# A change to a kernel

A Trainium2 kernel in raw Bass. Each change is traced through the code before it is run; then its result is given, and at the end why.

## The inputs

From the reference program:

~~~python
kernel_name = 'mk_sandwich_d1_jaxref_r8_2f93e9'
_drawn_inputs = setup_inputs
def setup_inputs(seed: int=0):
    np.random.seed(seed)
    _w = jnp.asarray
    def _L0_attn_setup():
        import math
        import jax, jax.numpy as jnp
        import numpy as np
        N_HEAD = 16
        key = jax.random.key(seed)
        k1, k2, k3, k4 = jax.random.split(key, 4)
        B, T, C, R = (4, 256, 128, 64)
        std = 0.02
        return {'hidden_states': jax.random.normal(k1, (B, T, C), dtype=jnp.float32), 'W_basis': jax.random.normal(k2, (R, C), dtype=jnp.float32) * std, 'W_v': jax.random.normal(k3, (C, C), dtype=jnp.float32) * std, 'b_v': jnp.zeros((C,), dtype=jnp.float32), 'W_o': jax.random.normal(k4, (C, C), dtype=jnp.float32) * std, 'b_o': jnp.zeros((C,), dtype=jnp.float32)}
    _L0_attn_in = _L0_attn_setup()
    def _L0_ffn_setup():
        import jax, jax.numpy as jnp
        import numpy as np
        D_IN, D_HID = (128, 512)
        def _ternary(key, shape):
            return jax.random.randint(key, shape, -1, 2).astype(jnp.float32)
        def _tlin(x, w, s):
            return jnp.einsum('bsi,oi->bso', x, w) * s
        key = jax.random.key(seed)
        ks = jax.random.split(key, 12)
        inv = lambda fan: 1.0 / np.sqrt(fan).astype(np.float32)
        return {'x': jax.random.normal(ks[0], (4, 256, D_IN), dtype=jnp.float32), 'w1_w': _ternary(ks[1], (D_HID, D_IN)), 'w1_s': jax.random.uniform(ks[2], (D_HID,), dtype=jnp.float32) * inv(D_IN), 'w2_w': _ternary(ks[3], (D_HID, D_IN)), 'w2_s': jax.random.uniform(ks[4], (D_HID,), dtype=jnp.float32) * inv(D_IN), 'h1_w': _ternary(ks[5], (D_HID, D_HID)), 'h1_s': jax.random.uniform(ks[6], (D_HID,), dtype=jnp.float32) * inv(D_HID), 'h2_w': _ternary(ks[7], (D_HID, D_HID)), 'h2_s': jax.random.uniform(ks[8], (D_HID,), dtype=jnp.float32) * inv(D_HID), 'w3_w': _ternary(ks[9], (D_IN, D_HID)), 'w3_s': jax.random.uniform(ks[10], (D_IN,), dtype=jnp.float32) * inv(D_HID)}
    _L0_ffn_in = _L0_ffn_setup()
    _d = {'L0_attn_hidden_states': _L0_attn_in['hidden_states'], 'L0_attn_W_basis': _L0_attn_in['W_basis'], 'L0_attn_W_v': _L0_attn_in['W_v'], 'L0_attn_b_v': _L0_attn_in['b_v'], 'L0_attn_W_o': _L0_attn_in['W_o'], 'L0_attn_b_o': _L0_attn_in['b_o'], 'L0_ffn_w1_w': _L0_ffn_in['w1_w'], 'L0_ffn_w1_s': _L0_ffn_in['w1_s'], 'L0_ffn_w2_w': _L0_ffn_in['w2_w'], 'L0_ffn_w2_s': _L0_ffn_in['w2_s'], 'L0_ffn_h1_w': _L0_ffn_in['h1_w'], 'L0_ffn_h1_s': _L0_ffn_in['h1_s'], 'L0_ffn_h2_w': _L0_ffn_in['h2_w'], 'L0_ffn_h2_s': _L0_ffn_in['h2_s'], 'L0_ffn_w3_w': _L0_ffn_in['w3_w'], 'L0_ffn_w3_s': _L0_ffn_in['w3_s']}
    _x0 = _d['L0_attn_hidden_states']
    _d['L0_attn_hidden_states'] = jax.random.normal(jax.random.fold_in(jax.random.key(seed), 1), (8, 1024, 128), dtype=_x0.dtype)
    del _x0
    return _d
def setup_inputs(seed=0):
    import zlib
    import numpy as np
    out = dict(_drawn_inputs(seed))
    spreads = {'L0_attn_b_v': (0.0, 0.1), 'L0_attn_b_o': (0.0, 0.1)}
    factors = {}
    for name, (base, spread) in spreads.items():
        noise = np.random.default_rng([zlib.crc32(name.encode()), seed]).standard_normal(out[name].shape)
        drawn = base * np.exp(spread * noise) if base else spread * noise
        out[name] = jnp.asarray(drawn.astype(out[name].dtype))
    for name, factor in factors.items():
        out[name] = (out[name] * factor).astype(out[name].dtype)
    return out
~~~

## The kernel

This version passes the check below. Parts that the changes do not touch are left out, as marked.

~~~python
from contextlib import ExitStack
import concourse.bass as bass
from concourse import mybir
F32 = mybir.dt.float32
F32R = mybir.dt.float32r
BF16 = mybir.dt.bfloat16
I32 = mybir.dt.int32
U32 = mybir.dt.uint32
ALU = mybir.AluOpType
ACT = mybir.ActivationFunctionType
AX_X = mybir.AxisListType.X
P = 128
BANK = 512
EPS = 1e-5
NEG = -3.0e38
def layer_kernel(nc, x, w_basis_dup_t, w_v, w_o_t, b_v, b_o, w_mlp_t, s_mlp, s_down, out):
    T = x.shape[1]
    B = x.shape[0]
    C = x.shape[2]
    R = w_basis_dup_t.shape[1] // 2
    HID = w_mlp_t.shape[1]
    KC = HID // P
    NT = T // P
    HALVES = T // BANK
    G = B * T // BANK
    GT = BANK // P
    SCALE = float(R) ** -0.5
    assert C == P and 2 * R == P and HALVES == 2 and B % 2 == 0
    half_tiles = [range(NT // 2), range(NT // 2, NT)]
    chunks = [(j, max(h * BANK, j * P), (h + 1) * BANK) for h in range(HALVES)
              for j in range((h + 1) * GT)]
    NCH = len(chunks)
    FIRST = GT
    diag_before = [sum(c[0] * P == c[1] for c in chunks[:n]) for n in range(NCH)]
    probs_at = [sum(c[2] - c[1] for c in chunks[:n]) for n in range(NCH)]
    probs_cols = sum(c[2] - c[1] for c in chunks)
    max_chunks = [(t, k, min(BANK, (t + 1) * P - k)) for t in range(NT)
                  for k in range(0, (t + 1) * P, BANK)]
    NMX = len(max_chunks)
    max_first = sum(c[0] < GT for c in max_chunks)
    OT = 2
    NG = NT // OT
    Q = 32
    QUADS = P // Q
    W1, W2, WH1, WH2, W3 = 0, 1, 2, 2 + KC, 2 + 2 * KC
    WK = W3 + 1
    w_at = [range(0, 2), range(2, 3), range(3, 5), range(5, 6), range(6, 8), range(8, 9), range(9, WK), range(0)]
    assert w_mlp_t.shape[0] == WK * P and KC * C == HID and len(w_at) == B
    with ExitStack() as ctx:
        def sb(name, shape, dt=F32, scope=ctx):
            return scope.enter_context(nc.sbuf_tensor(name, shape, dt))
        def sem(name):
            return ctx.enter_context(nc.semaphore(name))
        x_sb = sb("x_sb", [P, B * NT, C])
        w_hi = sb("w_hi", [P, WK, HID], F32R)
        w_lo = sb("w_lo", [P, WK, HID], F32R)
        scales = sb("scales", [P, 4, KC])
        s_down_col = sb("s_down_col", [P, 1])
        ident = sb("ident", [P, P])
        mask_own = sb("mask_own", [P, BANK], BF16)
        row_max_t = sb("row_max_t", [P, 32])
        max_junk = sb("max_junk", [P, 2, BANK], BF16)
        ones = sb("ones", [P, 2])
        lo_max = sb("lo_max", [P, 1])
        lo_flag = sb("lo_flag", [1, 1], I32)
        bn = sb("bn", [P, NT, 6])
        ln_mean = sb("ln_mean", [P, NT])
        ln_var = sb("ln_var", [P, NT])
        ln_rstd = sb("ln_rstd", [P, NT])
        ln_t = sb("ln_t", [P, NT])
        ln_bias = sb("ln_bias", [P, NT])
        post_bn = sb("post_bn", [P, NT, 6])
        post_v = sb("post_v", [P, NT])
        post_r2 = sb("post_r2", [P, NT])
        post_rstd = sb("post_rstd", [P, NT])
        post_t = sb("post_t", [P, NT])
        minus_half = sb("minus_half", [P, NT])
        o_sb = [sb(f"o_sb{p}", [P, NT, C + 1]) for p in range(2)]
        xn2 = sb("xn2", [P, GT, C])
        xt_hi = sb("xt_hi", [P, 1, BANK], F32R)
        xt_lo = sb("xt_lo", [P, 1, BANK], F32R)
        xn = [sb(f"xa{i}", [P, NT, C]) for i in range(3)]
# ... lines 83 to 85 left out
        with ExitStack() as one:
            w_raw = sb("w_raw", [P, WK, HID], F32, one)
            fold = sb("fold", [P, P], F32, one)
            w_basis = sb("w_basis", [P, P], F32, one)
            w_basis_x = sb("w_basis_x", [P, P], F32, one)
            w_v_sb = sb("w_v_sb", [P, P], F32, one)
            w_vx = sb("w_vx", [P, P], F32, one)
            w_o_sb = sb("w_o_sb", [P, P], F32, one)
            b_o_pad = sb("b_o_pad", [P, P], F32, one)
            w_mean = sb("w_mean", [P, 1], F32, one)
            xt = sb("xt", [P, T], F32, one)
            lat_hh = [sb(f"lat_hh{p}", [P, T], F32R, one) for p in range(2)]
            lat_hl = [sb(f"lat_hl{p}", [P, T], F32R, one) for p in range(2)]
            lat_l1 = [sb(f"lat_l1{p}", [R + 1, T], F32R, one) for p in range(2)]
            lat_hm = [sb(f"lat_hm{p}", [R + 1, T], F32R, one) for p in range(2)]
            row_max = sb("row_max", [P, 2, 32], F32, one)
            xb = sb("xb", [P, NT, C], F32, one)
        with ExitStack() as two:
            gate = sb("gate", [P, 2, BANK], F32, two)
            h1_full = sb("h1_full", [P, KC, BANK], F32, two)
            h2_full = sb("h2_full", [P, 2, BANK], F32, two)
            h1_hi = sb("h1_hi", [P, KC, BANK], F32R, two)
            h1_lo = sb("h1_lo", [P, KC, BANK], F32R, two)
            h2_hi = sb("h2_hi", [P, KC, BANK], F32R, two)
            h2_lo = sb("h2_lo", [P, KC, BANK], F32R, two)
            h3_full = sb("h3_full", [P, 2, BANK], F32, two)
# ... lines 112 to 115 left out
        with ExitStack() as one:
            ps = lambda name, shape: one.enter_context(nc.psum_tensor(name, shape, F32))
            ps_prep = ps("ps_prep", [P, 2, BANK])
            ps_max = ps("ps_max", [P, 2, BANK])
            ps_s = ps("ps_s", [P, 2, BANK])
            ps_yt = ps("ps_yt", [P, 2, BANK])
        with ExitStack() as two:
            ps = lambda name, shape: two.enter_context(nc.psum_tensor(name, shape, F32))
# ... lines 124 to 150 left out
        ln1_ready = sem("ln1_ready")
        xn_ready = sem("xn_ready")
        xn_dve_ready = sem("xn_dve_ready")
        t_done = sem("t_done")
        xt_ready = sem("xt_ready")
        lat_done = sem("lat_done")
        hh_ready = sem("hh_ready")
        hi_ready = sem("hi_ready")
        hm_ready = sem("hm_ready")
        lo_ready = sem("lo_ready")
        max_scores_done = sem("max_scores_done")
        max_ready = sem("max_ready")
        max_joined = sem("max_joined")
        max_row_done = sem("max_row_done")
        first_row_ready = sem("first_row_ready")
        max_row_ready = sem("max_row_ready")
        xb_ready = sem("xb_ready")
        xt_moved = [sem(f"xt_moved{h}") for h in range(HALVES)]
        scores_done = sem("scores_done")
        probs_ready = sem("probs_ready")
        diag_ready = sem("diag_ready")
        yt_done = sem("yt_done")
        yt_copied = sem("yt_copied")
        o_done = sem("o_done")
        o_ready = sem("o_ready")
        post_var = sem("post_var")
        post_ready = sem("post_ready")
# ... lines 178 to 205 left out
        class Steps:
            def __init__(self, eng, semaphore, base):
                self.eng, self.sem, self.value = eng, semaphore, base
            def then(self, ins):
                ins.then_inc(self.sem, 1)
                self.value = self.value + 1
                self.eng.wait_ge(self.sem, self.value)
# ... lines 213 to 222 left out
        AGGREGATE_STEPS = 2
        x_cols, y_cols = slice(0, GT), slice(GT, 2 * GT)
        BOTH_STEPS = 1 + AGGREGATE_STEPS
        def ln1_nth(b, h=1):
            return h + 1 if b == 0 else b + 2
        block = ctx.enter_context(nc.Block())
        @block.sync
        def _(sp):
            xr = x.rearrange("b (t p) c -> b p t c", p=P)
            for h in range(HALVES):
                s = half_tiles[h]
                sp.dma_start(x_sb[:, s.start:s.stop, :], xr[0, :, s.start:s.stop]).then_inc(x0_loaded[h], 16)
            sp.dma_start(w_basis[:], w_basis_dup_t).then_inc(w_basis_loaded, 16)
            for dst, src in ((w_v_sb[:], w_v), (w_o_sb[:], w_o_t), (w_vx[:, C - 1:C], b_v)):
                sp.dma_start(dst, src).then_inc(w_attn_loaded, 16)
            sp.wait_ge(pad_ready, 1)
            sp.dma_start(b_o_pad[C - 1:C, :], b_o).then_inc(w_attn_loaded, 16)
            for b in range(1, B):
                if b > 1:
                    sp.wait_ge(x_loaded, 16 * (b - 1))
                sp.dma_start(x_sb[:, bass.ts(b, NT), :], xr[b]).then_inc(x_loaded, 16)
                if b == 2:
                    sp.dma_start(w_raw[:], w_mlp_t.rearrange("(k p) n -> p k n", p=P)).then_inc(w_mlp_loaded, 16)
            def move_xt(b, h):
                sp.wait_ge(xb_ready, HALVES * (b - 2) + h + 1)
                sp.wait_ge(lat_done, HALVES * b)
                xt_blocks = xt[:, h * BANK:(h + 1) * BANK].rearrange("p (t k s) -> p t k s", k=QUADS, s=Q)
                for k in range(QUADS):
                    for c in range(QUADS):
                        sp.dma_start(xt_blocks[c * Q:(c + 1) * Q, :, k, :],
                                     xb[k * Q:(k + 1) * Q, h * GT:(h + 1) * GT, c * Q:(c + 1) * Q]
                                     ).then_inc(xt_moved[h], 16)
            def move_max_row(b):
                sp.wait_ge(max_joined, b + 1)
                row = lat_hm[b % 2][R:R + 1, :].bitcast(F32).rearrange("o (t k s) -> o t k s", k=QUADS, s=Q)
                for k in range(QUADS):
                    sp.dma_start(row[:, :, k, :], row_max_t[k * Q:k * Q + NT, :]).then_inc(max_row_ready, 16)
            for b in range(B - 1):
                if b + 2 < B:
                    move_xt(b + 2, 0)
                    move_xt(b + 2, 1)
                move_max_row(b + 1)
            sp.dma_start(scales[:], s_mlp).then_inc(s_loaded, 16)
            sp.dma_start(s_down_col[:], s_down).then_inc(s_loaded, 16)
            outr = out.rearrange("b (h t p) c -> (b h) p t c", p=P, t=GT)
            def store(g):
                sp.dma_start(outr[bass.ds(g, 1)].rearrange("g p t c -> (g p) t c"),
                             x_sb[:, bass.ts(g, GT), :]).then_inc(out_stored, 16)
            with sp.Fori(0, G - 1) as g:
                sp.wait_ge(out_ready, g + 1)
                store(g)
            sp.wait_ge(last_out_ready, 1)
            store(G - 1)
            sp.wait_ge(out_stored, 16 * G)
        @block.gpsimd
        def _(pool):
            st = Steps(pool, pool_step, 0)
            pool.memset(b_o_pad[:], 0.0).then_inc(pad_ready, 1)
            st.then(pool.memset(ident[:], 0.0))
            st.then(pool.affine_select(out=ident[:], in_=ident[:], compare_op=ALU.not_equal, fill=1.0,
                                       base=0, pattern=[[-1, P]], channel_multiplier=1))
            pool.memset(minus_half[:], -0.5)
            st.then(pool.affine_select(out=fold[:], in_=ident[:], compare_op=ALU.is_ge, fill=-1.0,
                                       base=C - 2, pattern=[[0, P]], channel_multiplier=-1))
            pool.affine_select(out=fold[:], in_=fold[:], compare_op=ALU.not_equal, fill=0.0,
                               base=-2 * (C - 1), pattern=[[1, P]],
                               channel_multiplier=1).then_inc(fold_ready, 1)
            for i in range(3):
                st.then(pool.memset(xn[i][:, :, C - 1:C], 1.0))
            st.then(pool.memset(ones[:], 1.0))
            st.then(pool.memset(mask_own[:], 0.0))
            st.then(pool.affine_select(out=mask_own[:], in_=mask_own[:], compare_op=ALU.is_ge, fill=NEG,
                                       base=BANK - P, pattern=[[-1, BANK]], channel_multiplier=1))
            st.then(pool.memset(lat_l1[0][R:R + 1, :].bitcast(F32), -1.0))
            st.then(pool.memset(row_max[:], 0.0))
            pool.memset(lat_l1[1][R:R + 1, :].bitcast(F32), -1.0).then_inc(consts_ready, 1)
            pool.wait_ge(consts_ready, 1)
            def rstd1(b, h=1, cols=slice(None)):
                pool.wait_ge(ln1_var, ln1_nth(b, h))
                pool.tensor_tensor(ln_rstd[:, cols], ln_var[:, cols], minus_half[:, cols],
                                   ALU.pow).then_inc(ln1_rstd, 1)
            rstd1(0, 0, x_cols)
            rstd1(0, 1, y_cols)
            def copy_hm(b, h):
                s = slice(h * BANK, (h + 1) * BANK)
                pool.wait_ge(hh_ready, HALVES * b + h + 1)
                pool.tensor_tensor(lat_hm[b % 2][0:R, s], lat_hh[b % 2][0:R, s].bitcast(F32),
                                   ones[0:R, 0:1].to_broadcast([R, BANK]),
                                   ALU.mult).then_inc(hm_ready, 1)
            def causal(b, j):
                n = j if j < GT else FIRST + j
                at = probs_at[n]
                pool.wait_ge(probs_ready, NCH * b + n + 1)
                pool.affine_select(out=probs[:, at:at + P], in_=probs[:, at:at + P], compare_op=ALU.is_ge,
                                   fill=0.0, base=0, pattern=[[1, P]],
                                   channel_multiplier=-1).then_inc(diag_ready, 1)
            def rstd_post(b):
                pool.wait_ge(post_var, b + 1)
                pool.tensor_tensor(post_rstd[:], post_v[:], minus_half[:], ALU.pow).then_inc(post_ready, 1)
            def rstd_both(n, cols=slice(None)):
                pool.wait_ge(both_var, n + 1)
                pool.tensor_tensor(ln_rstd[:, cols], ln_var[:, cols], minus_half[:, cols],
                                   ALU.pow).then_inc(both_ready, 1)
            def lo_weights(k):
                pool.wait_ge(w_hi_ready, k + 1)
                w = bass.ds(k, 1)
                pool.tensor_tensor(w_lo[:, w], w_raw[:, w], w_hi[:, w].bitcast(F32),
                                   ALU.subtract).then_inc(w_lo_ready, 1)
# ... lines 331 to 358 left out
            def add_y(g):
                pool.wait_ge(y_ln_ready, g + 1)
                xs = x_sb[:, bass.ts(g, GT), :]
                pool.tensor_tensor(xs, xs, y_ln[:], ALU.add).then_inc(out_ready, 1)
# ... lines 363 to 373 left out
        def _(act):
            def normalise(b, tiles, h=1, last=True):
                act.wait_ge(ln1_ready, ln1_nth(b, h))
                for t in tiles:
                    ins = act.activation(xn[b % 3][:, t, 0:C - 1], x_sb[:, b * NT + t, 0:C - 1],
                                         ACT.Identity, bias=ln_bias[:, t:t + 1], scale=ln_rstd[:, t:t + 1])
                if last:
                    ins.then_inc(xn_ready, 1)
            def copy_xt(b, h):
                act.wait_ge(t_done, HALVES * b + h + 1)
                act.copy(xt[:, h * BANK:(h + 1) * BANK], ps_prep[:, h, :]).then_inc(xt_ready, 1)
            def round_lat(b, h):
                s = slice(h * BANK, (h + 1) * BANK)
                act.wait_ge(lat_done, HALVES * b + h + 1)
                act.copy(lat_hh[b % 2][:, s], ps_prep[:, h, :]).then_inc(hh_ready, 1)
                act.copy(lat_hl[b % 2][0:R, s], ps_prep[0:R, h, :]).then_inc(hi_ready, 1)
            def exp(b, n):
                j, q, end = chunks[n]
                act.wait_ge(scores_done, NCH * b + n + 1)
                at = probs_at[n]
                act.activation(probs[:, at:at + end - q], ps_s[:, n % 2, 0:end - q], ACT.Exp,
                               scale=SCALE).then_inc(probs_ready, 1)
            def copy_yt(b, h):
                act.wait_ge(yt_done, HALVES * b + h + 1)
                act.copy(yt_sb[:, h * BANK:(h + 1) * BANK], ps_yt[:, h, :]).then_inc(yt_copied, 1)
            def copy_o(b, i, from_bank):
                act.wait_ge(o_done, NG * b + i + 1)
                if b >= 2:
                    act.wait_ge(x1_ready, b - 1)
                act.copy(o_sb[b % 2][:, OT * i:OT * (i + 1), :],
                         from_bank[:, 0:OT * (C + 1)].rearrange("p (t c) -> p t c", c=C + 1)).then_inc(o_ready, 1)
            def copy_max_row(b, h, bank):
                act.wait_ge(max_row_done, HALVES * b + h + 1)
                act.copy(lat_hm[b % 2][R:R + 1, h * BANK:(h + 1) * BANK],
                         bank[0:1, h, :]).then_inc(first_row_ready, 1)
            def hi_weights(k):
                act.wait_ge(w_mlp_loaded, 16)
                w = bass.ds(k, 1)
                act.copy(w_hi[:, w], w_raw[:, w]).then_inc(w_hi_ready, 1)
            def round_xt(g):
                act.wait_ge(t2_done, g + 1)
                act.copy(xt_hi[:, 0, :], ps_t[:].rearrange("p t c -> p (t c)")).then_inc(xt2_hi_ready, 1)
            act.wait_ge(basis_done, 1)
            act.copy(w_basis_x[:], ps_yt[:, 0, 0:P]).then_inc(basis_ready, 1)
            normalise(0, range(0, 2), 0)
            normalise(0, range(4, 6), 1)
            copy_xt(0, 0)
            round_lat(0, 0)
            copy_xt(0, 1)
            round_lat(0, 1)
            copy_max_row(0, 0, ps_yt)
            exp(0, 0)
            exp(0, 1)
# ... lines 427 to 433 left out
            for b in range(B):
# ... lines 435 to 462 left out
                if n < B:
                    copy_o(b, 1, ps_prep[:, 1, :])
                if b + 2 < B:
                    normalise(b + 2, range(6, 8))
                exp(b, 8)
                exp(b, 9)
                if n == B:
                    copy_o(b, 0, ps_prep[:, 1, :])
                exp(b, 10)
                for k in w_at[b]:
                    hi_weights(k)
                exp(b, 11)
                if n == B:
                    copy_o(b, 1, ps_prep[:, 1, :])
                if n < B:
                    copy_yt(b, 1)
            def silu(g, c):
                act.wait_ge(g_done, KC * g + c + 1)
                act.activation(gate[:, c % 2, :], ps_g[:, c % 2, :], ACT.Silu,
                               scale=scales[:, 0, c:c + 1]).then_inc(gate_ready, 1)
            def hi_h1(g, c):
                act.wait_ge(gated, KC * g + c + 1)
                act.copy(h1_hi[:, c, :], h1_full[:, c, :]).then_inc(h1_hi_ready, 1)
            def gelu2(g, c):
                act.wait_ge(h2_done, KC * g + c + 1)
                if c >= 2:
                    act.wait_ge(h2_ready, KC * g + c - 1)
                act.activation(h2_full[:, c % 2, :], ps_h[:, c % 2, :], ACT.Gelu,
                               scale=scales[:, 2, c:c + 1]).then_inc(h2_act, 1)
            def hi_h2(g, c):
                act.wait_ge(h2_act, KC * g + c + 1)
                act.copy(h2_hi[:, c, :], h2_full[:, c % 2, :]).then_inc(h2_hi_ready, 1)
            def gelu3(g, c):
                act.wait_ge(h3_done, KC * g + c + 1)
                if c >= 2:
                    act.wait_ge(h3_ready, KC * g + c - 1)
                act.activation(h3_full[:, c % 2, :], ps_h[:, c % 2, :], ACT.Gelu,
                               scale=scales[:, 3, c:c + 1]).then_inc(h3_act, 1)
            def hi_h3(g, c):
                act.wait_ge(h3_act, KC * g + c + 1)
                act.copy(h3_hi[:, c, :], h3_full[:, c % 2, :]).then_inc(h3_hi_ready, 1)
            def scale_y(g):
                act.wait_ge(y_done, g + 1)
                act.activation(yt[:], ps_y[:].rearrange("p t n -> p (t n)"), ACT.Copy,
                               scale=s_down_col[:, 0:1]).then_inc(yt_ready, 1)
# ... lines 508 to 555 left out
        def _(v):
            st = Steps(v, dve_step, 0)
            def ln1_stats(b, half, loaded=None):
                if loaded is not None:
                    v.wait_ge(loaded, 16)
                elif half == 0:
                    v.wait_ge(x_loaded, 16 * b)
                for t in half_tiles[half]:
                    ins = v.bn_stats(bn[:, t, :], x_sb[:, b * NT + t, :])
                return ins
            def ln1_variance(b, ins, cols=slice(None)):
                st.then(ins)
                if b > 0:
                    v.wait_ge(xn_ready, HALVES * b)
                aggregate(v, st, bn[:, cols], ln_mean[:, cols], ln_var[:, cols],
                          ln_t[:, cols], EPS).then_inc(ln1_var, 1)
            def ln1_scale(b, h=1, cols=slice(None)):
                v.wait_ge(ln1_rstd, ln1_nth(b, h))
                v.scalar_tensor_tensor(out=ln_bias[:, cols], in0=ln_mean[:, cols], scalar=-1.0,
                                       in1=ln_rstd[:, cols], op0=ALU.mult,
                                       op1=ALU.mult).then_inc(ln1_ready, 1)
            def normalise_first(h, tiles):
                for t in tiles:
                    ins = v.tensor_scalar(xn[0][:, t, 0:C - 1], x_sb[:, t, 0:C - 1], ln_mean[:, t:t + 1],
                                          ln_rstd[:, t:t + 1], ALU.subtract, ALU.mult)
                ins.then_inc(xn_dve_ready, 1)
            def fold_values():
                v.wait_ge(w_attn_loaded, 64)
                v.tensor_scalar(w_vx[:, 0:C - 1], w_v_sb[:, 0:C - 1], w_v_sb[:, C - 1:C], None,
                                ALU.subtract).then_inc(w_vx_ready, 1)
            def centre_output():
                v.wait_ge(w_x_done, 1)
                st.then(v.tensor_tensor(w_x[:, 0:C], ps_yt[:, 1, 0:C], b_o_pad[:], ALU.add))
                st.then(v.reduce_sum(w_mean[:], w_x[:, 0:C], AX_X))
                st.then(v.tensor_scalar(w_mean[:], w_mean[:], 1.0 / C, None, ALU.mult))
                v.tensor_copy(w_x[:, C:C + 1], ident[:, C - 1:C])
                v.tensor_scalar(w_x[:, 0:C], w_x[:, 0:C], w_mean[:, 0:1], None,
                                ALU.subtract).then_inc(w_x_ready, 1)
            def lo_lat(b, h):
                p, s = b % 2, slice(h * BANK, (h + 1) * BANK)
                v.wait_ge(hh_ready, HALVES * b + h + 1)
                v.tensor_tensor(lat_hl[p][R:P, s], ps_prep[R:P, h, :],
                                lat_hh[p][R:P, s].bitcast(F32), ALU.subtract)
                v.wait_ge(hi_ready, HALVES * b + h + 1)
                v.tensor_tensor(lat_l1[p][0:R, s], ps_prep[0:R, h, :],
                                lat_hh[p][0:R, s].bitcast(F32), ALU.subtract).then_inc(lo_ready, 1)
            def take_max(b, *ns):
                for n in ns:
                    t, k, width = max_chunks[n]
                    v.wait_ge(max_scores_done, NMX * b + n + 1)
                    if k + width == (t + 1) * P:
                        v.tensor_tensor_reduce(max_junk[:, n % 2, 0:width], ps_max[:, n % 2, 0:width],
                                               mask_own[:, BANK - width:BANK], 1.0, NEG, ALU.add, ALU.max,
                                               row_max[:, k // BANK, t:t + 1]).then_inc(max_ready, 1)
                    else:
                        v.reduce_max(row_max[:, k // BANK, t:t + 1], ps_max[:, n % 2, 0:width],
                                     AX_X).then_inc(max_ready, 1)
            def join_max(b):
                v.wait_ge(max_ready, NMX * (b + 1))
                two = slice(GT, NT)
                ins = v.tensor_tensor(row_max[:, 0, two], row_max[:, 0, two], row_max[:, 1, two], ALU.max)
                if b == 0:
                    ins.then_inc(max_joined, 1)
                else:
                    st.then(ins)
                    if b > 1:
                        v.wait_ge(max_row_ready, 16 * QUADS * (b - 1))
                    v.transpose(row_max_t[:], row_max[:, 0, :]).then_inc(max_joined, 1)
            def transpose_blocks(b, h):
                v.wait_ge(xn_ready, HALVES * b + h + 1)
                if b > 2:
                    v.wait_ge(xt_moved[h], 16 * QUADS * QUADS * (b - 2))
                s = slice(h * GT, (h + 1) * GT)
                v.transpose(xb[:, s, :].rearrange("p t c -> p (t c)"),
                            xn[b % 3][:, s, :].rearrange("p t c -> p (t c)")).then_inc(xb_ready, 1)
            def post_stats(b, groups):
                for i in groups:
                    v.wait_ge(o_ready, NG * b + i + 1)
                    for t in range(OT * i, OT * (i + 1)):
                        ins = v.bn_stats(post_bn[:, t, :], o_sb[b % 2][:, t, 0:C])
                return ins
            def post_variance(b, ins):
                r = o_sb[b % 2][:, :, C]
                st.then(ins)
                v.tensor_tensor(post_t[:], post_bn[:, :, 1], post_bn[:, :, 4], ALU.subtract)
                v.tensor_tensor(post_v[:], post_bn[:, :, 2], post_bn[:, :, 5], ALU.add)
                st.then(v.scalar_tensor_tensor(out=post_r2[:], in0=r, scalar=EPS, in1=r,
                                               op0=ALU.mult, op1=ALU.mult))
                v.scalar_tensor_tensor(out=post_t[:], in0=post_t[:], scalar=0.25, in1=post_t[:],
                                       op0=ALU.mult, op1=ALU.mult)
                st.then(v.scalar_tensor_tensor(out=post_v[:], in0=post_v[:], scalar=1.0 / C, in1=post_r2[:],
                                               op0=ALU.mult, op1=ALU.add))
                v.tensor_tensor(post_v[:], post_v[:], post_t[:], ALU.add).then_inc(post_var, 1)
            def add_x1(b):
                v.wait_ge(post_ready, b + 1)
                for t in range(NT):
                    xs = x_sb[:, b * NT + t, :]
                    ins = v.scalar_tensor_tensor(out=xs, in0=o_sb[b % 2][:, t, 0:C],
                                                 scalar=post_rstd[:, t:t + 1], in1=xs,
                                                 op0=ALU.mult, op1=ALU.add)
                ins.then_inc(x1_ready, 1)
            def prep_step(b):
                n = b + 1
                lo_lat(n, 0)
                if b + 2 < B:
                    ln1_scale(b + 2)
                if b > 0:
                    last = post_stats(b - 1, range(2, NG))
                lo_lat(n, 1)
                take_max(n, 0, 1)
                if b > 0:
                    post_variance(b - 1, last)
                take_max(n, 2, 3, 4, 5)
                if b + 2 < B:
                    transpose_blocks(b + 2, 0)
                take_max(n, 6, 7, 8, 9)
                if b + 2 < B:
                    transpose_blocks(b + 2, 1)
                take_max(n, 10, 11)
                join_max(n)
                post_stats(b, range(0, 2))
                if b > 0:
                    add_x1(b - 1)
                if b + 3 < B:
                    ln1_stats(b + 3, 0)
                    ln1_variance(b + 3, ln1_stats(b + 3, 1))
                elif b + 3 == B:
                    v.wait_ge(x1_ready, 1)
                    x1_stats(0)
                    both_variance(0, x1_stats(1, at=GT))
            def x1_stats(g, at=0):
                for t in range(GT):
                    ins = v.bn_stats(bn[:, at + t, :], x_sb[:, bass.ds(g * GT + t, 1), :])
                return ins
            def both_variance(n, ins, cols=slice(None)):
                st = Steps(v, both_step, BOTH_STEPS * n)
                st.then(ins)
                aggregate(v, st, bn[:, cols], ln_mean[:, cols], ln_var[:, cols], ln_t[:, cols],
                          EPS).then_inc(both_var, 1)
            def normalise_x1(g, at=0):
                for t in range(GT):
                    a = at + t
                    ins = v.tensor_scalar(xn2[:, t, :], x_sb[:, bass.ds(g * GT + t, 1), :],
                                          ln_mean[:, a:a + 1], ln_rstd[:, a:a + 1],
                                          ALU.subtract, ALU.mult)
                ins.then_inc(xn2_ready, 1)
            def lo_xt(g):
                v.wait_ge(xt2_hi_ready, g + 1)
                v.tensor_tensor(xt_lo[:, 0, :], ps_t[:].rearrange("p t c -> p (t c)"),
                                xt_hi[:, 0, :].bitcast(F32), ALU.subtract).then_inc(xt2_ready, 1)
            def gate_h1(g, c):
                v.wait_ge(gate_ready, KC * g + c + 1)
                v.wait_ge(u_done, KC * g + c + 1)
                v.scalar_tensor_tensor(out=h1_full[:, c, :], in0=ps_u[:, c % 2, :],
                                       scalar=scales[:, 1, c:c + 1], in1=gate[:, c % 2, :],
                                       op0=ALU.mult, op1=ALU.mult).then_inc(gated, 1)
            def lo_h1(g, c):
                v.wait_ge(h1_hi_ready, KC * g + c + 1)
                v.tensor_tensor(h1_lo[:, c, :], h1_full[:, c, :], h1_hi[:, c, :].bitcast(F32),
                                ALU.subtract).then_inc(h1_ready, 1)
            def lo_h2(g, c):
                v.wait_ge(h2_hi_ready, KC * g + c + 1)
                v.tensor_tensor(h2_lo[:, c, :], h2_full[:, c % 2, :], h2_hi[:, c, :].bitcast(F32),
                                ALU.subtract).then_inc(h2_ready, 1)
            def lo_h3(g, c):
                v.wait_ge(h3_hi_ready, KC * g + c + 1)
                v.tensor_tensor(h3_lo[:, c, :], h3_full[:, c % 2, :], h3_hi[:, c, :].bitcast(F32),
                                ALU.subtract).then_inc(h3_ready, 1)
            def y_stats(g):
                v.wait_ge(y_back, g + 1)
                for t in range(GT):
                    ins = v.bn_stats(bn[:, GT + t, :], ps_y[:, t, :])
                return ins
            def normalise_y(g, first=False):
                if not first:
                    v.wait_ge(out_ready, g)
                for t in range(GT):
                    a = GT + t
                    ins = v.tensor_scalar(y_ln[:, t, :], ps_y[:, t, :], ln_mean[:, a:a + 1],
                                          ln_rstd[:, a:a + 1], ALU.subtract, ALU.mult)
                ins.then_inc(y_ln_ready, 1)
# ... lines 737 to 840 left out
        def _(pe):
# ... lines 842 to 844 left out
            def keep_clock(n):
                for _ in range(n):
                    pe.matmul(ps_s[:, 0, 0:P], ident[:], ident[:], start=True, stop=True)
            def transpose_x(b, h):
                pe.wait_ge(xn_ready, HALVES * b + h + 1)
                for t in half_tiles[h]:
                    c = t * P - h * BANK
                    ins = pe.transpose(ps_prep[:, h, c:c + P], xn[b % 3][:, t, :], ident[:])
                ins.then_inc(t_done, 1)
            def latents(b, h):
                if b < 2:
                    pe.wait_ge(xt_ready, HALVES * b + h + 1)
                else:
                    pe.wait_ge(xt_moved[h], 16 * QUADS * QUADS * (b - 1))
                    pe.wait_ge(o_ready, NG * (b - 2) + 1 + h)
                pe.matmul(ps_prep[:, h, :], w_basis_x[:], xt[:, h * BANK:(h + 1) * BANK],
                          start=True, stop=True).then_inc(lat_done, 1)
            def max_scores(b, *ns):
                p = b % 2
                for n in ns:
                    t, k, width = max_chunks[n]
                    h = t * P // BANK
                    if n == 0 or n == max_first:
                        pe.wait_ge(hi_ready, HALVES * b + h + 1)
                        pe.wait_ge(lo_ready, HALVES * b + h + 1)
                    if n >= 2:
                        pe.wait_ge(max_ready, NMX * b + n - 1)
                    elif b == 1:
                        pe.wait_ge(first_row_ready, HALVES)
                    elif b > 1:
                        pe.wait_ge(o_ready, NG * (b - 2) + 3 + n)
                    pe.matmul(ps_max[:, n % 2, 0:width], lat_hh[p][:, t * P:(t + 1) * P],
                              lat_hl[p][:, k:k + width], start=True, stop=True).then_inc(max_scores_done, 1)
            def lay_max(b, h, bank):
                for t in half_tiles[h]:
                    c = t * P - h * BANK
                    ins = pe.transpose(bank[0:1, h, c:c + P], row_max[:, 0, t:t + 1], ident[:])
                ins.then_inc(max_row_done, 1)
            def scores(b, n):
                p = b % 2
                j, q, end = chunks[n]
                if n == 0 or n == FIRST:
                    h = n // FIRST
                    if b == 0:
                        pe.wait_ge(first_row_ready, h + 1)
                    else:
                        pe.wait_ge(max_row_ready, 16 * QUADS * b)
                    pe.wait_ge(hm_ready, HALVES * b + h + 1)
                if n >= 2:
                    pe.wait_ge(probs_ready, NCH * b + n - 1)
                k = slice(j * P, (j + 1) * P)
                pe.matmul(ps_s[:, n % 2, 0:end - q], lat_hh[p][:, k], lat_hl[p][:, q:end],
                          start=True, stop=False)
                pe.matmul(ps_s[:, n % 2, 0:end - q], lat_l1[p][:, k], lat_hm[p][:, q:end],
                          start=False, stop=True).then_inc(scores_done, 1)
            def attend(b, n):
                j, q, end = chunks[n]
                h = n // FIRST if n < FIRST else 1
                at = probs_at[n]
                if j * P == q:
                    pe.wait_ge(diag_ready, NT * b + j + 1)
                else:
                    pe.wait_ge(probs_ready, NCH * b + n + 1)
                if j == 0 and b > 0:
                    pe.wait_ge(yt_copied, HALVES * (b - 1) + h + 1)
                stop = j == (h + 1) * GT - 1
                ins = pe.matmul(ps_yt[:, h, q - h * BANK:end - h * BANK], xn[b % 3][:, j, :],
                                probs[:, at:at + end - q], start=(j == 0), stop=stop)
                if stop:
                    ins.then_inc(yt_done, 1)
            def project(b, i, to_bank):
                h = i // 2
                if b == 0 and i == 0:
                    pe.wait_ge(w_x_ready, 1)
                pe.wait_ge(yt_copied, HALVES * b + h + 1)
                for t in range(OT * i, OT * (i + 1)):
                    c = (t - OT * i) * (C + 1)
                    ins = pe.matmul(to_bank[:, c:c + C + 1], yt_sb[:, t * P:(t + 1) * P], w_x[:],
                                    start=True, stop=True)
                ins.then_inc(o_done, 1)
            def step(b):
                n = b + 1
                latents(n, 0)
                latents(n, 1)
                if b > 0:
                    scores(b, 0)
                    scores(b, 1)
                    project(b - 1, 2, ps_max[:, 0, :])
                    project(b - 1, 3, ps_max[:, 1, :])
                    scores(b, 2)
                    scores(b, 3)
                    attend(b, 0)
                    attend(b, 1)
                    scores(b, 4)
                    attend(b, 2)
                    attend(b, 3)
                else:
                    scores(b, 4)
                max_scores(n, 0, 1)
# ... lines 944 to 959 left out
                attend(b, 7)
                max_scores(n, 9)
                scores(b, 9)
                max_scores(n, 10)
                attend(b, 8)
                scores(b, 10)
                max_scores(n, 11)
                scores(b, 11)
                attend(b, 9)
                attend(b, 10)
                attend(b, 11)
            keep_clock(7)
            pe.wait_ge(xn_dve_ready, 1)
            transpose_x(0, 0)
            pe.wait_ge(basis_ready, 1)
            latents(0, 0)
            pe.wait_ge(xn_dve_ready, 2)
            transpose_x(0, 1)
            max_scores(0, 0, 1, 2, 3)
            latents(0, 1)
            pe.wait_ge(max_ready, max_first)
            lay_max(0, 0, ps_yt)
            pe.wait_ge(w_vx_ready, 1)
            pe.matmul(ps_yt[:, 1, 0:P], w_vx[:], w_o_sb[:], start=True, stop=True).then_inc(w_x_done, 1)
# ... lines 984 to 1001 left out
            transpose_x(1, 1)
            pe.wait_ge(max_joined, 1)
            lay_max(0, 1, ps_max)
            for b in range(B - 1):
                step(b)
            def transpose_x1(g):
                pe.wait_ge(xn2_ready, g + 1)
                for t in range(GT):
                    ins = pe.transpose(ps_t[:, t, :], xn2[:, t, :], ident[:])
                ins.then_inc(t2_done, 1)
# ... lines 1012 to 1022 left out
            attend(last, 3)
            pe.wait_ge(o_ready, NG * last - 1)
            transpose_x1(0)
            scores(last, 5)
# ... lines 1027 to 1031 left out
            pe.wait_ge(flag_step, 1)
            pe.wait_ge(o_ready, NG * last)
            pe.matmul(ps_prep[0:1, 1, 0:1], lo_max[:], ones[:, 0:1], start=True,
                      stop=True).then_inc(flag_step, 1)
# ... lines 1036 to 1043 left out
            attend(last, 9)
            pe.wait_ge(o_ready, NG * last + 1)
            project(last, 1, ps_prep[:, 1, :])
            any_lo = pe.value_load(lo_flag[0:1, 0:1], min_val=0, max_val=1)
            def product(bank, weights, hi, lo, general, ready=None, before=0):
                for k, (chunk, cols) in enumerate(weights):
                    if ready is not None:
# ... lines 1051 to 1056 left out
            def columns(c):
                return slice(c * P, (c + 1) * P)
            def up(g, c, general):
                if c == 0:
                    pe.wait_ge(xt2_ready, g + 1)
                if c >= 2:
                    pe.wait_ge(gated, KC * g + c - 1)
                product(ps_g[:, c % 2, :], [(W1, columns(c))], xt_hi, xt_lo, general).then_inc(g_done, 1)
                product(ps_u[:, c % 2, :], [(W2, columns(c))], xt_hi, xt_lo, general).then_inc(u_done, 1)
            def hidden2(g, general, first=False):
                for c in range(KC):
                    if first and c < 2:
                        pe.wait_ge(yt_copied, HALVES * (B - 1) + c + 1)
                    if c >= 2:
                        pe.wait_ge(h2_act, KC * g + c - 1)
                    elif not first:
                        pe.wait_ge(h3_act, KC * g + c - 1)
                    product(ps_h[:, c % 2, :], [(WH1 + k, columns(c)) for k in range(KC)], h1_hi, h1_lo,
                            general, h1_ready if c == 0 else None, KC * g).then_inc(h2_done, 1)
                    if first and c == 0:
                        pe.wait_ge(o_ready, NG * last + 3)
                        project(last, 3, ps_prep[:, 1, :])
            def hidden3(g, c, general):
                if c < 2:
                    pe.wait_ge(h2_act, KC * g + c + 3)
                else:
                    pe.wait_ge(h3_act, KC * g + c - 1)
                product(ps_h[:, c % 2, :], [(WH2 + k, columns(c)) for k in range(KC)], h2_hi, h2_lo,
                        general, h2_ready if c == 0 else None, KC * g).then_inc(h3_done, 1)
            def down(g, general, first=False):
                if not first:
                    pe.wait_ge(y_ln_ready, g)
                else:
                    pe.wait_ge(o_ready, NG * B)
                product(ps_y[:].rearrange("p t n -> p (t n)"), [(W3, columns(k)) for k in range(KC)],
                        h3_hi, h3_lo, general, h3_ready, KC * g).then_inc(y_done, 1)
            def transpose_y(g):
                pe.wait_ge(yt_ready, g + 1)
                for t in range(GT):
                    ins = pe.transpose(ps_y[:, t, :], yt[:, t * P:(t + 1) * P], ident[:])
                ins.then_inc(y_back, 1)
            def mlp_step(g, general, has_t=True, has_3=True, has_y=True, first=False):
# ... lines 1099 to 1109 left out
                if first:
                    pe.wait_ge(o_ready, NG * last + 2)
                    project(last, 2, ps_prep[:, 1, :])
                if has_y:
# ... lines 1114 to 1136 left out
def kernel(**inputs):
# ... lines 1138 to 1141 left out
    def a(name):
        return np.asarray(inputs[name])
# ... lines 1144 to 1159 left out
    for name, value in in_map.items():
        value = np.ascontiguousarray(value)
        arrays[name + "_dram"] = value
        args.append(nc.dram_tensor(name + "_dram", value.shape, mb.dt.from_np(value.dtype),
                                   kind="ExternalInput").ap())
    x = in_map["x"]
    args.append(nc.dram_tensor("out_dram", x.shape, mb.dt.from_np(x.dtype), kind="ExternalOutput").ap())
# ... lines 1167 to 1170 left out
~~~

## The check

Each version is built for the chip and then run in the instruction-level simulator with its race detector on. The run must end, and the outputs must be finite and agree with the reference within bounds. A version can fail by a data race, a semaphore race, a deadlock, NaN or inf, wrong values, a read of memory that it has not written, or a refusal by the build. The simulator fills memory that was never written with NaN and refuses most reads of bytes that still belong to an earlier tile. The race detector takes semaphore waits and drains, with what follows from them, as order. Queue order serves between TensorE's matmuls and transposes, except in the row-tile case below; on another engine it does not order a compute instruction's write after an earlier compute instruction's read, whatever the distance. It also counts as data races, when nothing orders them, two engines on one PSUM bank and 32-partition quadrant, reads included; two matmuls from different row tiles of one tiling mode into one bank and quadrant; and two Pool instructions in which different Q7 cores both read or both write the same 16 partitions, the cores being counted from each operand's start partition. A wait on an engine's compute instruction covers its earlier compute instructions. Most reads of SBUF or PSUM bytes last written under another tensor's name are refused, padding included.

## Change 1, to the kernel above

~~~diff
--- before.py
+++ after.py
@@ -40,8 +40,6 @@
     max_first = sum(c[0] < GT for c in max_chunks)
     OT = 2
     NG = NT // OT
-    Q = 32
-    QUADS = P // Q
     W1, W2, WH1, WH2, W3 = 0, 1, 2, 2 + KC, 2 + 2 * KC
     WK = W3 + 1
     w_at = [range(0, 2), range(2, 3), range(3, 5), range(5, 6), range(6, 8), range(8, 9), range(9, WK), range(0)]
@@ -58,7 +56,6 @@
         s_down_col = sb("s_down_col", [P, 1])
         ident = sb("ident", [P, P])
         mask_own = sb("mask_own", [P, BANK], BF16)
-        row_max_t = sb("row_max_t", [P, 32])
         max_junk = sb("max_junk", [P, 2, BANK], BF16)
         ones = sb("ones", [P, 2])
         lo_max = sb("lo_max", [P, 1])
@@ -98,8 +95,7 @@
             lat_hl = [sb(f"lat_hl{p}", [P, T], F32R, one) for p in range(2)]
             lat_l1 = [sb(f"lat_l1{p}", [R + 1, T], F32R, one) for p in range(2)]
             lat_hm = [sb(f"lat_hm{p}", [R + 1, T], F32R, one) for p in range(2)]
-            row_max = sb("row_max", [P, 2, 32], F32, one)
-            xb = sb("xb", [P, NT, C], F32, one)
+            row_max = sb("row_max", [P, 2, NT], F32, one)
         with ExitStack() as two:
             gate = sb("gate", [P, 2, BANK], F32, two)
             h1_full = sb("h1_full", [P, KC, BANK], F32, two)
@@ -162,10 +158,7 @@
         max_ready = sem("max_ready")
         max_joined = sem("max_joined")
         max_row_done = sem("max_row_done")
-        first_row_ready = sem("first_row_ready")
         max_row_ready = sem("max_row_ready")
-        xb_ready = sem("xb_ready")
-        xt_moved = [sem(f"xt_moved{h}") for h in range(HALVES)]
         scores_done = sem("scores_done")
         probs_ready = sem("probs_ready")
         diag_ready = sem("diag_ready")
@@ -243,25 +236,6 @@
                 sp.dma_start(x_sb[:, bass.ts(b, NT), :], xr[b]).then_inc(x_loaded, 16)
                 if b == 2:
                     sp.dma_start(w_raw[:], w_mlp_t.rearrange("(k p) n -> p k n", p=P)).then_inc(w_mlp_loaded, 16)
-            def move_xt(b, h):
-                sp.wait_ge(xb_ready, HALVES * (b - 2) + h + 1)
-                sp.wait_ge(lat_done, HALVES * b)
-                xt_blocks = xt[:, h * BANK:(h + 1) * BANK].rearrange("p (t k s) -> p t k s", k=QUADS, s=Q)
-                for k in range(QUADS):
-                    for c in range(QUADS):
-                        sp.dma_start(xt_blocks[c * Q:(c + 1) * Q, :, k, :],
-                                     xb[k * Q:(k + 1) * Q, h * GT:(h + 1) * GT, c * Q:(c + 1) * Q]
-                                     ).then_inc(xt_moved[h], 16)
-            def move_max_row(b):
-                sp.wait_ge(max_joined, b + 1)
-                row = lat_hm[b % 2][R:R + 1, :].bitcast(F32).rearrange("o (t k s) -> o t k s", k=QUADS, s=Q)
-                for k in range(QUADS):
-                    sp.dma_start(row[:, :, k, :], row_max_t[k * Q:k * Q + NT, :]).then_inc(max_row_ready, 16)
-            for b in range(B - 1):
-                if b + 2 < B:
-                    move_xt(b + 2, 0)
-                    move_xt(b + 2, 1)
-                move_max_row(b + 1)
             sp.dma_start(scales[:], s_mlp).then_inc(s_loaded, 16)
             sp.dma_start(s_down_col[:], s_down).then_inc(s_loaded, 16)
             outr = out.rearrange("b (h t p) c -> (b h) p t c", p=P, t=GT)
@@ -294,7 +268,6 @@
             st.then(pool.affine_select(out=mask_own[:], in_=mask_own[:], compare_op=ALU.is_ge, fill=NEG,
                                        base=BANK - P, pattern=[[-1, BANK]], channel_multiplier=1))
             st.then(pool.memset(lat_l1[0][R:R + 1, :].bitcast(F32), -1.0))
-            st.then(pool.memset(row_max[:], 0.0))
             pool.memset(lat_l1[1][R:R + 1, :].bitcast(F32), -1.0).then_inc(consts_ready, 1)
             pool.wait_ge(consts_ready, 1)
             def rstd1(b, h=1, cols=slice(None)):
@@ -405,7 +378,7 @@
             def copy_max_row(b, h, bank):
                 act.wait_ge(max_row_done, HALVES * b + h + 1)
                 act.copy(lat_hm[b % 2][R:R + 1, h * BANK:(h + 1) * BANK],
-                         bank[0:1, h, :]).then_inc(first_row_ready, 1)
+                         bank[0:1, h, :]).then_inc(max_row_ready, 1)
             def hi_weights(k):
                 act.wait_ge(w_mlp_loaded, 16)
                 w = bass.ds(k, 1)
@@ -469,13 +442,20 @@
                 if n == B:
                     copy_o(b, 0, ps_prep[:, 1, :])
                 exp(b, 10)
-                for k in w_at[b]:
-                    hi_weights(k)
                 exp(b, 11)
+                if b + 2 < B:
+                    copy_xt(b + 2, 0)
                 if n == B:
                     copy_o(b, 1, ps_prep[:, 1, :])
                 if n < B:
                     copy_yt(b, 1)
+                if b + 2 < B:
+                    copy_xt(b + 2, 1)
+                if n < B:
+                    copy_max_row(n, 0, ps_max)
+                    copy_max_row(n, 1, ps_max)
+                for k in w_at[b]:
+                    hi_weights(k)
             def silu(g, c):
                 act.wait_ge(g_done, KC * g + c + 1)
                 act.activation(gate[:, c % 2, :], ps_g[:, c % 2, :], ACT.Silu,
@@ -614,20 +594,7 @@
                 v.wait_ge(max_ready, NMX * (b + 1))
                 two = slice(GT, NT)
                 ins = v.tensor_tensor(row_max[:, 0, two], row_max[:, 0, two], row_max[:, 1, two], ALU.max)
-                if b == 0:
-                    ins.then_inc(max_joined, 1)
-                else:
-                    st.then(ins)
-                    if b > 1:
-                        v.wait_ge(max_row_ready, 16 * QUADS * (b - 1))
-                    v.transpose(row_max_t[:], row_max[:, 0, :]).then_inc(max_joined, 1)
-            def transpose_blocks(b, h):
-                v.wait_ge(xn_ready, HALVES * b + h + 1)
-                if b > 2:
-                    v.wait_ge(xt_moved[h], 16 * QUADS * QUADS * (b - 2))
-                s = slice(h * GT, (h + 1) * GT)
-                v.transpose(xb[:, s, :].rearrange("p t c -> p (t c)"),
-                            xn[b % 3][:, s, :].rearrange("p t c -> p (t c)")).then_inc(xb_ready, 1)
+                ins.then_inc(max_joined, 1)
             def post_stats(b, groups):
                 for i in groups:
                     v.wait_ge(o_ready, NG * b + i + 1)
@@ -666,12 +633,7 @@
                 if b > 0:
                     post_variance(b - 1, last)
                 take_max(n, 2, 3, 4, 5)
-                if b + 2 < B:
-                    transpose_blocks(b + 2, 0)
-                take_max(n, 6, 7, 8, 9)
-                if b + 2 < B:
-                    transpose_blocks(b + 2, 1)
-                take_max(n, 10, 11)
+                take_max(n, 6, 7, 8, 9, 10, 11)
                 join_max(n)
                 post_stats(b, range(0, 2))
                 if b > 0:
@@ -852,11 +814,7 @@
                     ins = pe.transpose(ps_prep[:, h, c:c + P], xn[b % 3][:, t, :], ident[:])
                 ins.then_inc(t_done, 1)
             def latents(b, h):
-                if b < 2:
-                    pe.wait_ge(xt_ready, HALVES * b + h + 1)
-                else:
-                    pe.wait_ge(xt_moved[h], 16 * QUADS * QUADS * (b - 1))
-                    pe.wait_ge(o_ready, NG * (b - 2) + 1 + h)
+                pe.wait_ge(xt_ready, HALVES * b + h + 1)
                 pe.matmul(ps_prep[:, h, :], w_basis_x[:], xt[:, h * BANK:(h + 1) * BANK],
                           start=True, stop=True).then_inc(lat_done, 1)
             def max_scores(b, *ns):
@@ -870,7 +828,7 @@
                     if n >= 2:
                         pe.wait_ge(max_ready, NMX * b + n - 1)
                     elif b == 1:
-                        pe.wait_ge(first_row_ready, HALVES)
+                        pe.wait_ge(max_row_ready, HALVES)
                     elif b > 1:
                         pe.wait_ge(o_ready, NG * (b - 2) + 3 + n)
                     pe.matmul(ps_max[:, n % 2, 0:width], lat_hh[p][:, t * P:(t + 1) * P],
@@ -885,10 +843,7 @@
                 j, q, end = chunks[n]
                 if n == 0 or n == FIRST:
                     h = n // FIRST
-                    if b == 0:
-                        pe.wait_ge(first_row_ready, h + 1)
-                    else:
-                        pe.wait_ge(max_row_ready, 16 * QUADS * b)
+                    pe.wait_ge(max_row_ready, HALVES * b + h + 1)
                     pe.wait_ge(hm_ready, HALVES * b + h + 1)
                 if n >= 2:
                     pe.wait_ge(probs_ready, NCH * b + n - 1)
@@ -930,6 +885,7 @@
                     scores(b, 0)
                     scores(b, 1)
                     project(b - 1, 2, ps_max[:, 0, :])
+                    pe.wait_ge(max_row_ready, HALVES * b + 2)
                     project(b - 1, 3, ps_max[:, 1, :])
                     scores(b, 2)
                     scores(b, 3)
@@ -966,8 +922,17 @@
                 max_scores(n, 11)
                 scores(b, 11)
                 attend(b, 9)
+                if b + 2 < B:
+                    pe.wait_ge(o_ready, NG * b + 1)
+                    transpose_x(b + 2, 0)
                 attend(b, 10)
                 attend(b, 11)
+                if b + 2 < B:
+                    pe.wait_ge(o_ready, NG * b + 2)
+                    transpose_x(b + 2, 1)
+                pe.wait_ge(max_joined, n + 1)
+                lay_max(n, 0, ps_max)
+                lay_max(n, 1, ps_max)
             keep_clock(7)
             pe.wait_ge(xn_dve_ready, 1)
             transpose_x(0, 0)
~~~

### Trace

1. The hunks, in order.
 - `Q`, `QUADS`, `row_max_t` and `xb` go. `row_max` shrinks from 32 to NT = 8 columns.
 - Semaphores `first_row_ready`, `xb_ready` and `xt_moved` go.
 - SP loses `move_xt` and `move_max_row`.
 - Pool loses the memset of `row_max`.
 - ACT: `copy_max_row` increments `max_row_ready`. The loop gains `copy_xt(b + 2, h)` and `copy_max_row(n, h, ps_max)`, and `hi_weights` moves to its end.
 - DVE: `join_max` ends at the max, and `transpose_blocks` goes.
 - PE: `latents` waits on `xt_ready`; `max_scores` and `scores` wait on `max_row_ready`. `step` gains one wait before `project(b - 1, 3, ...)`, and `transpose_x(b + 2, h)` and `lay_max(n, h, ps_max)` at its end.

2. Is `row_max` without a memset read unwritten? `lay_max` reads `row_max[:, 0, t]` for t = 0..7. `max_chunks` is (t, 0) for t = 0..3, and (t, 0) and (t, 512) for t = 4..7. So plane 0 is written for all t, plane 1 only for t = 4..7, and `join_max` touches only `two = slice(GT, NT)`. Nothing unwritten is read. Next batch: `take_max(n+1, 0)` overwrites column 0 after `max_scores_done`, from a PE matmul issued after `lay_max(n, 1)`; a wait on PE covers its earlier reads.

3. Counts. `max_row_done` and `max_row_ready` reach 2 in batch 0, then two more per batch from `lay_max(n, *)` and `copy_max_row(n, *)`. `scores(b, 0)` asks 2b+1 and `scores(b, 4)` asks 2b+2, which match. `copy_xt` runs for batches 0 and 1 in the prologue, then 2..7 for b = 0..5; `latents(7, 1)` asks 16, which is the total. Each of these semaphores has one incrementing engine, so no count can be met by a stranger.

4. Does `transpose_x(b + 2, 0)` overwrite a live `ps_prep` bank? The old `latents` waited for `o_ready` at `NG * (b - 2) + 1 + h`, so banks 0 and 1 carry `copy_o(b, 0)` and `copy_o(b, 1)`. The new waits are `NG * b + 1` and `NG * b + 2`, the same values. For b = 0 they are 1 and 2, for b = 5 they are 21 and 22. The latents of batch n were in these banks earlier, and the projections already had to follow their readers. `copy_xt` then reads the bank, and `latents(b + 2, h)` follows `xt_ready`. Ordered.

5. `xt` itself: the removed `sp.wait_ge(lat_done, HALVES * b)` protected it from being overwritten before `latents(b + 1)`. Now `copy_xt(b + 2, h)` waits on `t_done` from a transpose that follows `latents(b + 1, *)` on PE. That wait covers the reads.

6. Could PE and ACT wait on each other at the end of a step? PE: attend 9, transpose half 0, attends 10 and 11, transpose half 1, wait `max_joined`, two `lay_max`. ACT: exps 10 and 11, `copy_xt` 0, `copy_yt(b, 1)`, `copy_xt` 1, two `copy_max_row`. `scores(b, 11)` is before attend 9, so ACT reaches `copy_xt`; `copy_yt` needs attend 11, which needs only exp 11 and Pool's `causal(b, 7)`. `copy_o(b, 1, ...)` and `normalise(b + 2, range(6, 8))` precede exp 8. `max_joined` needs DVE to finish maxima 0..11, all issued. The printed lines hold no cycle.

7. `hi_weights` now follows `copy_yt(b, 1)`. If Pool ran `lo_weights(k)` before `causal(b, 7)`, there would be a cycle: Pool on `w_hi_ready`, ACT on `yt_done`, PE on `diag_ready`. Pool's loop order is left out, so this stays open.

8. `ps_max` after `lay_max`. In step b, `scores(b, 0)` waits 2b+1, so bank 0 is free for `project(b - 1, 2, ...)`; the added `HALVES * b + 2` frees bank 1. For b = 1 these are 3 and 4. Before `lay_max(n, ...)` the DVE readers are finished by `max_joined`. `max_scores(1, 0)` waits `HALVES` = 2.

9. The same place for the last batch lies in left-out lines. `project(last - 1, 3, ...)` there gets no new wait; if it wrote `ps_max` bank 1, ACT's `copy_max_row(7, 1, ps_max)` could still be reading. A printed hint goes the other way: before the flag matmul into `ps_prep[0:1, 1, 0:1]` stands `pe.wait_ge(o_ready, NG * last)`, the count of `copy_o(6, 3)`. Such a wait makes sense if that projection used `ps_prep` bank 1. `transpose_x1(0)` waits 27 for `copy_o(6, 2)`. Not decided by printed lines.

10. Waits lost with `transpose_blocks`: DVE no longer sees `xn_ready` of batch b+2. `ln1_variance` has its own `v.wait_ge(xn_ready, HALVES * b)`, but `both_variance(0)` at b = 5 waits only on `x1_ready`. Can Pool's `rstd_both(0)` overwrite `ln_rstd` while ACT still normalises batch 7? DVE first passes `take_max(6, 11)`. That matmul follows `scores(5, 10)` on PE, which waits `probs_ready` at 12·5+9, hence `exp(5, 8)`. On ACT, exp 8 follows `normalise(7, range(6, 8))`. So `both_var` is already after that read. DVE's own reads of `ln_mean` are covered by `st.then(ins)`.

11. `lat_hm[n % 2]` row R: its old readers are the scores of batch n-2, finished before ACT passed their exps. The copy from partition 0 to 64 is the prologue's form. `xn[(b+2)%3]` column C-1 was set by Pool before any `diag_ready`, which PE has waited on. Its next overwrite, `normalise(b+5)`, must already follow `attend(b+2)`, which PE issues after this transpose.

12. Legality and space: an fp32 transpose from SBUF to PSUM and ACT copies from PSUM are legal by the Trainium skill's PSUM page. SBUF use falls. `row_max` stays behind the `lat_*` tensors, and its last read is in step 6, before the MLP writes.

13. Weighing: no printed line gives a failure. The riskiest new accesses are the `ps_prep` transposes, closed by the two `o_ready` waits, and `ln_rstd`, closed by the wait in `scores(5, 10)`. The remaining doubt is the unprinted tail projection (a race) and Pool's order (a hang). A pass is the likelier forecast.

Verdict before the run: it passes the check (chance of passing: 70 in 100).

### Result

The version passed the check. It also gave the right result on a Trainium2 chip.

## Why change 1 passed

A near version failed with a data race:

~~~text
PsumBankConflict: PSUM bank conflict (core 0): PE WRITE(ps_max) and the earlier Activation READ(ps_max) both use PSUM bank 3, partitions 0-31, and nothing orders them: the earlier instruction is Activation instruction #55 and engine PE is only synchronized with Activation instructions through #54.
Prior Instruction I-491 : ACT TensorCopy wait:S[max_row_done]>=4 out=[dt.float32r@lat_hm1_set+66048:[[1024, 1], [1, 512]]] in=[dt.float32@ps_max_set+512:[[1024, 1], [1, 512]]]  update:S[max_row_ready]++1
[cut]
~~~

From that version to this one:

~~~diff
--- before.py
+++ after.py
@@ -886,4 +886,5 @@
                     scores(b, 1)
                     project(b - 1, 2, ps_max[:, 0, :])
+                    pe.wait_ge(max_row_ready, HALVES * b + 2)
                     project(b - 1, 3, ps_max[:, 1, :])
                     scores(b, 2)
~~~

The maximum row now crosses PSUM: `lay_max(n, 0, ps_max)` and `lay_max(n, 1, ps_max)` write partition 0 of both `ps_max` banks at the end of `step`, and ACT's `copy_max_row` reads them. In the following `step` the next PE writers of those banks are `project(b - 1, 2, ps_max[:, 0, :])` and `project(b - 1, 3, ps_max[:, 1, :])`. `scores(b, 0)` waits `max_row_ready` only to `HALVES * b + h + 1` with h = 0, which is 3 for b = 1, so it frees bank 0 alone. `pe.wait_ge(max_row_ready, HALVES * b + 2)`, 4 for b = 1, frees bank 1.

The near version lacks only that line. Its message names an ACT read of `ps_max_set+512`, the second bank, into `lat_hm1`, waiting `max_row_done` for 4: `copy_max_row(1, 1, ps_max)`. PE was synchronized only through the ACT instruction before it. The PE write is likely `project(0, 3, ...)`; the message prints no operand for it.

The rule is the PSUM page's and the check's: two engines may not touch one bank and quadrant at once, and TensorE writing against a ScalarE read raises `PSUM_COLLISION` on trn2.

The trace in hindsight. The forecast was right. Step 8 decided it: it gives bank 0 to the wait of 2b+1 and bank 1 to the added wait, 3 and 4 for b = 1, the order whose absence the near version reports. The weighing in step 13 ranked the `ps_prep` transposes and `ln_rstd` as riskiest and kept bank 1 of `ps_max` only as the doubt about the tail projection; it left out the same bank inside `step`, though the near version broke on that bank at batch 1.

Steps 7 and 9 rested on left-out lines, and step 6 closed only over the printed ones. The pass settles in the simulator that Pool's order causes no hang and that the tail projection does not race; the chip run gave the right result.

To carry over. When a row moves to PSUM and another engine copies it out bank by bank, check for each bank that the next TensorE writer waits for that bank's own copy; a wait for the first copy does not free the second bank.
